# A change to a kernel

A Trainium2 kernel in raw Bass. Each change is traced through the code before it is run; then its result is given, and at the end why.

## The inputs

From the reference program:

~~~python
kernel_name = 'mk_perceiver_d2_seqx_r2_5f44da'
~~~

The reference program's inputs, by name, type and shape:

~~~text
x: float32 [1, 256, 512]
ctx_1024: float32 [1, 25088, 512]
L0_xattn_W: float32 [512, 1024]
L0_xattn_b: float32 [512]
L0_attn_Wqkv: float32 [1536, 512]
L0_attn_bqkv: float32 [1536]
L0_attn_Wo: float32 [512, 512]
L0_attn_bo: float32 [512]
L0_ffn_gate_w: float32 [16, 512]
L0_ffn_gate_bias: float32 [16]
L0_ffn_w1: float32 [16, 384, 512]
L0_ffn_w2: float32 [16, 512, 384]
L0_ffn_w3: float32 [16, 384, 512]
L0_ffn_ws1: float32 [384, 512]
L0_ffn_ws2: float32 [512, 384]
L0_ffn_ws3: float32 [384, 512]
L1_xattn_Wq: float32 [512, 512]
L1_xattn_bq: float32 [512]
L1_xattn_Wk: float32 [512, 512]
L1_xattn_bk: float32 [512]
L1_xattn_Wv: float32 [512, 512]
L1_xattn_bv: float32 [512]
L1_xattn_Wo: float32 [512, 512]
L1_xattn_bo: float32 [512]
L1_attn_w_qkv: float32 [512, 1536]
L1_attn_b_qkv: float32 [1536]
L1_attn_w_o: float32 [512, 512]
L1_attn_b_o: float32 [512]
L1_ffn_gate_w: float32 [512, 8]
L1_ffn_gate_b: float32 [8]
L1_ffn_w1: float32 [8, 512, 2048]
L1_ffn_b1: float32 [8, 2048]
L1_ffn_w2: float32 [8, 2048, 512]
L1_ffn_b2: float32 [8, 512]
L1_ffn_ln_g: float32 [512]
L1_ffn_ln_b: float32 [512]
~~~

## The kernel

This version passes the check below. Parts that the changes do not touch are left out, as marked.

~~~python
from contextlib import ExitStack
import numpy as np
import concourse.bass as bass
from concourse import mybir
P = 128
F32 = mybir.dt.float32
F32R = mybir.dt.float32r
ALU = mybir.AluOpType
ACT = mybir.ActivationFunctionType
AX = mybir.AxisListType
D = 512
NC = 4
NCTX = 25088
GT = 256
NG = NCTX // GT
NT = NCTX // P
NCH = 4 * NT
H = 16
SCALE = float(1.0 / np.sqrt(np.float32(32.0)))
NEG = -1.0e30
C_L0Q, C_L0K, C_L1XQ, C_L1XK, C_L1AQ, C_L1AK = 0, 4, 8, 12, 16, 20
R_L0X, R_L0V, R_L0O, R_XV, R_XO, R_AV, R_AO = range(7)
BSLOT = [0, 1, 2, 3, 0, 1, 2]
# ... lines 24 to 40 left out
    def matmul(self, *a, **k):
        return "matmul", a, k
    def transpose(self, *a, **k):
        return "transpose", a, k
    def activation(self, *a, **k):
        return "activation", a, k
    def tensor_tensor(self, *a, **k):
        return "tensor_tensor", a, k
    def tensor_scalar(self, *a, **k):
        return "tensor_scalar", a, k
    def scalar_tensor_tensor(self, *a, **k):
        return "scalar_tensor_tensor", a, k
    def tensor_reduce(self, *a, **k):
        return "tensor_reduce", a, k
    def tensor_copy(self, *a, **k):
        return "tensor_copy", a, k
    def reciprocal(self, *a, **k):
        return "reciprocal", a, k
    def memset(self, *a, **k):
        return "memset", a, k
# ... lines 61 to 66 left out
    def dma_start(self, *a, **k):
        return "dma_start", a, k
class Queues:
# ... lines 70 to 74 left out
    def op(self, eng, fn, *waits, inc=True):
        waits = [w for w in waits if w is not None]
        if self.chained and eng in ("act", "dve", "pool") and self.n[eng]:
            waits.append((eng, self.n[eng]))
        need = []
        for s, v in waits:
            if self.seen[eng].get(s, 0) < v:
                self.seen[eng][s] = v
                need.append((s, v))
        if inc:
            self.n[eng] += 1
        self.q[eng].append((need, fn(Noted()), eng if inc else None, 1))
        return (eng, self.n[eng])
    def dma(self, fn, sem, *waits):
        need = []
        for s, v in [w for w in waits if w is not None]:
            if self.seen["sp"].get(s, 0) < v:
                self.seen["sp"][s] = v
                need.append((s, v))
        self.n[sem] = self.n.get(sem, 0) + 16
        self.q["sp"].append((need, fn(Noted()), sem, 16))
        return (sem, self.n[sem])
    def play(self, eng, e, sems):
        for need, (name, args, kw), sem, by in self.q[eng]:
            for s, v in need:
                e.wait_ge(sems[s], v)
            ins = CALLS[name](e, args, kw)
            if sem is not None:
                ins.then_inc(sems[sem], by)
def build(nc, a):
    K = Queues()
# ... lines 106 to 119 stand in the diff
        BC = sb("BC", [P, 24])
        ident = sb("ident", [P, P])
        mask0 = sb("mask0", [P, 384])
        mask1 = sb("mask1", [P, 256])
        lt = sb("lt", [P, 256])
        st = sb("st", [P, 2, 6])
        mv = sb("mv", [P, 2, 2])
        rstd = sb("rstd", [P, 2])
# ... lines 128 to 135 stand in the diff
        m_x = dma(lambda e: e.dma_start(X[:, :, :], a["x"]), "d_x")
        m_wkv = dma(lambda e: e.dma_start(WA[:, 0:4096], a["wkv"]), "d_wa")
        m_bc = dma(lambda e: e.dma_start(BC[:, :], a["bcol"]), "d_bc")
        def load_bias(r, *w):
            s = BSLOT[r]
# ... lines 141 to 147 stand in the diff
                                             fill=1.0, base=0, pattern=[[-1, P]], channel_multiplier=1))
        op("pool", lambda e: e.memset(mask0[:, :], 0.0))
        op("pool", lambda e: e.affine_select(out=mask0[:, 0:128], in_=mask0[:, 0:128], compare_op=ALU.is_ge,
                                             fill=NEG, base=0, pattern=[[-1, P]], channel_multiplier=1))
        op("pool", lambda e: e.affine_select(out=mask0[:, 128:256], in_=mask0[:, 128:256], compare_op=ALU.is_ge,
                                             fill=NEG, base=-1, pattern=[[1, P]], channel_multiplier=-1))
        op("pool", lambda e: e.affine_select(out=mask0[:, 256:384], in_=mask0[:, 256:384], compare_op=ALU.is_ge,
                                             fill=NEG, base=0, pattern=[[-1, P]], channel_multiplier=1))
        op("pool", lambda e: e.memset(mask1[:, :], 0.0))
        for w in range(2):
            op("pool", lambda e, w=w: e.memset(mask1[0:64, 128 * w + 64:128 * w + 128], NEG))
            op("pool", lambda e, w=w: e.memset(mask1[64:128, 128 * w:128 * w + 64], NEG))
        op("pool", lambda e: e.memset(lt[:, :], 1.0))
        op("pool", lambda e: e.affine_select(out=lt[:, :].rearrange("p (a b) -> p a b", a=16),
# ... lines 162 to 168 stand in the diff
            m_wsplit = op("dve", lambda e, m=m: e.tensor_tensor(
                WKV[:, 2 * m + 1, :, :], wraw[:, m], WKV[:, 2 * m, :, :].bitcast(F32), ALU.subtract), m_wkv, hi)
        m_wl0 = dma(lambda e: e.dma_start(WA[:, :], a["l0a"]), "d_wa", m_wsplit)
        NP1 = NG // 2
        sums = small[:, 0:4 * NG]
        m_red = []
# ... lines 175 to 189 stand in the diff
            for i in range(2):
                op("dve", lambda e, i=i: e.bn_stats(st[:, i, :], X[:, i, :]), *w)
                m = op("dve", lambda e, i=i: e.bn_aggr(mv[:, i, :], st[:, i, :]))
            op("pool", lambda e: e.tensor_scalar(rstd[:, :], mv[:, :, 1], 1e-5, None, ALU.add), m)
            m = op("pool", lambda e: e.tensor_tensor(rstd[:, :], rstd[:, :], half[:, :], ALU.pow))
            for i in range(2):
                m = op("dve", lambda e, i=i: e.tensor_scalar(
                    XN[:, i, :], X[:, i, :], mv[:, i, 0:1], rstd[:, i:i + 1], ALU.subtract, ALU.mult), m)
            return m
        def transpose_to(dst, src, m_src, *w, roll=0, unroll=0):
            for c in range(NC):
# ... lines 201 to 204 left out
                if c % 2:
                    b = c // 2
                    d = dst[:, 2 * b:2 * b + 2, :]
                    s = bank(b).rearrange("p (c i) -> p c i", c=2)
                    if not roll:
                        out = op("act" if b else "dve", lambda e, d=d, s=s, b=b: (
                            e.activation(d, s, ACT.Copy) if b else e.tensor_copy(d, s)), m)
                    else:
                        op("dve", lambda e, d=d, s=s: e.tensor_copy(d[:, :, 0:256 - roll], s[:, :, roll:256]), m)
                        out = op("dve", lambda e, d=d, s=s: e.tensor_copy(d[:, :, 256 - roll:256], s[:, :, 0:roll]))
                    if not b:
                        first = out
# ... lines 217 to 228 stand in the diff
                                                      start=(c == 0), stop=False), *m_xt, m_l0x, inc=False)
            for c in range(NC):
                m = op("pe", lambda e, i=i, c=c: e.matmul(bank(2 + i), SBC[:, c, :], w0[:, 1, c, :],
# ... lines 232 to 248 stand in the diff
            su = small[:, 16:48].rearrange("p (h i) -> p h i", i=2)
            rc = small[:, 48:80].rearrange("p (h i) -> p h i", i=2)
            m = layernorm(XN, last("pe"))
            m_xt = transpose_to(XT, XN, m, roll=roll)
            for m8 in range(8):
                b = 2 + m8 // 2
                o = 256 * (m8 % 2)
                for c in range(NC):
                    m = op("pe", lambda e, m8=m8, c=c, b=b, o=o: e.matmul(
                        bank(b, o, 256), wq[:, c, 128 * m8:128 * m8 + 128], XT[:, c, :],
                        start=(c == 0), stop=(c == NC - 1)), *m_xt, m_w, inc=(c == NC - 1))
                if m8 % 2:
                    for z in (m8 - 1, m8):
                        oz = 256 * (z % 2)
                        if z < 4:
                            m_q = op("dve", lambda e, z=z, b=b, oz=oz: e.tensor_scalar(
                                QT[:, z, :], bank(b, oz, 256), BC[:, cq + z:cq + z + 1], SCALE, ALU.add, ALU.mult),
                                m, m_bc)
                        else:
                            m_q = op("dve", lambda e, z=z, b=b, oz=oz: e.tensor_scalar(
# ... lines 269 to 277 left out
            for i in range(2):
                m_xb = op("dve", lambda e, i=i: e.tensor_tensor(X[:, i, :], X[:, i, :], BI[:, BSLOT[ro], :], ALU.add),
# ... lines 280 to 282 left out
            m_ex = {}
# ... lines 284 to 328 left out
            m = op("dve", lambda e: e.reciprocal(rc, su), m_ex[3])
            for i in range(2):
                m = op("dve", lambda e, i=i: e.tensor_tensor(
                    AT[:, i, :].rearrange("p (h d) -> p h d", h=H), bank(6 + i).rearrange("p (h d) -> p h d", h=H),
                    rc[:, :, i].unsqueeze(2).to_broadcast([P, H, 32]), ALU.mult), m_pvs[15])
            m_at = transpose_to(ATT, AT, m, m_sm[3], roll=(256 - roll) % 256)
            for i in range(2):
                for c in range(NC):
                    m = op("pe", lambda e, i=i, c=c: e.matmul(
                        bank(2 + i), ATT[:, c, 128 * i:128 * i + 128], wo[:, c, :],
# ... lines 339 to 348 stand in the diff
            for x in range(n):
                vv = v[:, x * E:(x + 1) * E]
                o = vv.unsqueeze(1).to_broadcast([P, E, E])
                s = vv.unsqueeze(2).to_broadcast([P, E, E])
                l = lt[:, :].rearrange("p (a b) -> p a b", a=16)[:, 0:E, 0:E]
                op("dve", lambda e, x=x, o=o, s=s: e.tensor_tensor(g[:, x], o, s, ALU.is_equal))
                op("dve", lambda e, x=x, l=l: e.tensor_tensor(g[:, x], g[:, x], l, ALU.mult), m_const)
# ... lines 356 to 362 stand in the diff
        m_gw = dma(lambda e: e.dma_start(small[:, 0:80], a["l0g"]), "d_g", last("dve"), last("act"))
        m_xt = transpose_to(XT, XNF, m)
        comb = small[:, 80:112].rearrange("p (i n) -> p i n", i=2)
        sc, v, rk, t16 = small[:, 112:128], small[:, 128:144], small[:, 144:160], small[:, 160:176]
        gs, gm, t1 = small[:, 176:180], small[:, 180:184], small[:, 184:185]
        tmp = small[:, 768:1024]
        for i in range(2):
            for c in range(NC):
                m = op("pe", lambda e, i=i, c=c: e.matmul(bank(3, 16 * i, 16), XT[:, c, 128 * i:128 * i + 128],
                                                          gw[:, c, :], start=(c == 0), stop=(c == NC - 1)),
                       *m_xt, m_gw, inc=(c == NC - 1))
        m_gate = m
        for i in range(2):
# ... lines 376 to 383 left out
            gmb = gm.unsqueeze(2).to_broadcast([P, 4, 4])
            v4 = v.rearrange("p (g a) -> p g a", g=4)
            t4 = t16.rearrange("p (g a) -> p g a", g=4)
            op("dve", lambda e: e.tensor_tensor(v4, v4, gmb, ALU.mult))
            op("dve", lambda e: e.tensor_scalar(t4, gmb, -1.0, 1.0e30, ALU.add, ALU.mult))
            op("dve", lambda e: e.tensor_tensor(v, v, t16, ALU.add))
            ranks(rk, v, 16, tmp)
            op("dve", lambda e: e.tensor_scalar(t16, rk, 4.0, None, ALU.is_lt))
            op("dve", lambda e: e.tensor_tensor(t16, t16, sc, ALU.mult))
            op("dve", lambda e: e.tensor_reduce(t1, t16, axis=AX.X, op=ALU.add))
# ... lines 394 to 452 stand in the diff
        for g in range(3):
# ... lines 454 to 472 stand in the diff
        m_pro = last("dve")
        K.chained = False
        nm = small[:, 0:16].rearrange("p (b s) -> p b s", b=4)
        su = small[:, 16:32].rearrange("p (b s) -> p b s", b=4)
# ... lines 477 to 492 stand in the diff
                    n += 1
                    m = op("pe", lambda e, wh=wh, xh=xh, c=c, n=n: e.matmul(
                        bank(4, 0, GT), WKV[:, wh, c, 128 * ch:128 * ch + 128], CTX[:, b, xh, c, :],
                        start=(n == 1), stop=(n == 12)), m_lo[g], m_klo.get(m_kprev[0]), inc=(n == 12))
# ... lines 497 to 512 stand in the diff
                m = op("pe", lambda e, xh=xh, wh=wh, c=c, n=n: e.matmul(
                    bank(5), CTX[:, b, xh, c, j:j + 128], WKV[:, 2 + wh, c, :],
                    start=(n == 0), stop=(n == 11)), m_lo[g], m_vev.get(t - 1), inc=(n == 11))
            if half:
                m_vp[t] = m
        def evac_v(t):
            m_vev[t] = op("dve", lambda e: e.tensor_tensor(V[:, t % 2, :], bank(5), BI[:, BSLOT[R_XV], :], ALU.add),
                          m_vp[t], m_vs.get(4 * (t - 2) + 3), m_bi[R_XV])
        def scores(k):
            t, c = k // 4, k % 4
# ... lines 523 to 532 stand in the diff
            pb = 2 * (k % 2)
            m_mx[k] = op("dve", lambda e: e.tensor_reduce(
                nm[:, b, :].rearrange("p (a s) -> p a s", a=2),
                PB[:, pb:pb + 2, :].rearrange("p a (s i) -> p a s i", s=2), axis=AX.X, op=ALU.max, negate=True),
                m_s[k], m_ex.get(k - 4))
            for s in range(4):
                m = op("act", lambda e, s=s: e.activation(
                    EE[:, b, s, :], bank(pb + s // 2, 256 * (s % 2), 256), ACT.Exp, bias=nm[:, b, s:s + 1],
                    accum_out=su[:, b, s:s + 1]), m_mx[k], m_pv.get(k - 4), m_rc.get(k - 4), inc=(s == 3))
            m_ex[k] = m
        def scale_v(k):
            b, t, c = k % 4, k // 4, k % 4
            m_rc[k] = op("dve", lambda e: e.reciprocal(rc[:, b, :], su[:, b, :]), m_ex[k], m_vs.get(k - 4))
            m_vs[k] = op("pool", lambda e: e.tensor_tensor(
                VS[:, b, :].rearrange("p (s d) -> p s d", s=4),
                V[:, t % 2, 128 * c:128 * c + 128].rearrange("p (s d) -> p s d", s=4),
                rc[:, b, :].unsqueeze(2).to_broadcast([P, 4, 32]), ALU.mult), m_rc[k], m_pv.get(k - 4), m_vev[t])
        def mix(k):
            t, c, b = k // 4, k % 4, k % 4
            for s in range(4):
                m = op("pe", lambda e, s=s: e.matmul(
                    PB[32 * s:32 * s + 32, 6 + c // 2, 256 * (c % 2):256 * (c % 2) + 256],
                    VS[:, b, 32 * s:32 * s + 32], EE[:, b, s, :],
# ... lines 556 to 570 stand in the diff
            g, tt = t // 2, t % 2
            scores(k)
            softmax(k)
            if k >= 1:
# ... lines 575 to 593 stand in the diff
        mix(NCH - 2)
        mix(NCH - 1)
        K.chained = True
        m = m_pv[NCH - 1]
        for b in range(2):
            m2 = op("act" if b else "dve", lambda e, b=b: (
                e.activation(OT[:, 2 * b:2 * b + 2, :].rearrange("p c i -> p (c i)"), bank(6 + b), ACT.Copy) if b
                else e.tensor_copy(OT[:, 0:2, :].rearrange("p c i -> p (c i)"), bank(6))), m)
        m1 = last("dve")
        for i in range(2):
# ... lines 604 to 632 stand in the diff
            for c in range(NC):
                m = op("pe", lambda e, i=i, c=c: e.matmul(bank(3, 8 * i, 8), XT[:, c, 128 * i:128 * i + 128],
                                                          gw[:, c, :], start=(c == 0), stop=(c == NC - 1)),
                       *m_xt, m_b1, inc=(c == NC - 1))
        comb = small[:, 80:96].rearrange("p (i n) -> p i n", i=2)
        lg, rk, t8, mxv, sv = small[:, 112:120], small[:, 120:128], small[:, 128:136], small[:, 136:137], small[:, 137:138]
        m_gate = m
        for i in range(2):
            op("dve", lambda e, i=i: e.tensor_tensor(lg, bank(3, 8 * i, 8), gbb, ALU.add), m_gate, last("act"))
            op("dve", lambda e: e.tensor_scalar(lg, lg, 1.0 / 0.9, None, ALU.mult))
            ranks(rk, lg, 8, tmp[:, 0:64])
            m = op("dve", lambda e: e.tensor_reduce(mxv, lg, axis=AX.X, op=ALU.max, negate=True))
            m = op("act", lambda e: e.activation(t8, lg, ACT.Exp, bias=mxv), m)
            op("dve", lambda e: e.tensor_scalar(rk, rk, 2.0, None, ALU.is_lt))
            op("dve", lambda e: e.tensor_tensor(t8, t8, rk, ALU.mult), m)
# ... lines 648 to 696 stand in the diff
        down1(127)
        K.chained = True
        for i in range(2):
            op("dve", lambda e, i=i: e.bn_stats(st[:, i, :], ACC[:, i, :]))
            m = op("dve", lambda e, i=i: e.bn_aggr(mv[:, i, :], st[:, i, :]))
        op("pool", lambda e: e.tensor_scalar(rstd[:, :], mv[:, :, 1], 1e-5, None, ALU.add), m)
        m = op("pool", lambda e: e.tensor_tensor(rstd[:, :], rstd[:, :], half[:, :], ALU.pow))
        for i in range(2):
            op("dve", lambda e, i=i: e.tensor_scalar(
                ACC[:, i, :], ACC[:, i, :], mv[:, i, 0:1], rstd[:, i:i + 1], ALU.subtract, ALU.mult), m)
            op("dve", lambda e, i=i: e.tensor_tensor(ACC[:, i, :], ACC[:, i, :], lng, ALU.mult), m_ln)
            op("dve", lambda e, i=i: e.tensor_tensor(ACC[:, i, :], ACC[:, i, :], lnb, ALU.add))
            m2 = op("dve", lambda e, i=i: e.tensor_tensor(X[:, i, :], X[:, i, :], ACC[:, i, :], ALU.add))
        m_out = dma(lambda e: e.dma_start(a["out"], X[:, :, :]), "d_out", m2)
        sems = {}
        for s in K.n:
            if s != "sp":
                sems[s] = ctx.enter_context(nc.semaphore("s_" + s))
        block = ctx.enter_context(nc.Block())
        @block.sync
        def _(e):
# ... lines 718 to 720 left out
        def _(e):
            K.play("pe", e, sems)
        @block.scalar
        def _(e):
            K.play("act", e, sems)
        @block.vector
        def _(e):
            K.play("dve", e, sems)
        @block.gpsimd
        def _(e):
            K.play("pool", e, sems)
def layout(inp):
# ... lines 733 to 741 left out
    ctx = f["ctx_1024"].reshape(NG, GT, NC, P).transpose(0, 3, 2, 1).reshape(NG, P, NC * GT)
# ... lines 743 to 746 left out
    w1 = np.concatenate([f["L0_ffn_w1"], f["L0_ffn_ws1"][None]])
    w2 = np.concatenate([f["L0_ffn_w2"], f["L0_ffn_ws2"][None]])
    w3 = np.concatenate([f["L0_ffn_w3"], f["L0_ffn_ws3"][None]])
    l0f = np.stack([flat(rows(w1[e].T), rows(w3[e].T), rows(w2[e].T)) for e in range(17)])
    l1f = []
# ... lines 752 to 785 left out
~~~

## The check

Each version is built for the chip and then run in the instruction-level simulator with its race detector on. The run must end, and the outputs must be finite and agree with the reference within bounds. A version can fail by a data race, a semaphore race, a deadlock, NaN or inf, wrong values, a read of memory that it has not written, or a refusal by the build. The simulator fills memory that was never written with NaN and refuses most reads of bytes that still belong to an earlier tile.

## Change 1, to the kernel above

~~~diff
--- before.py
+++ after.py
@@ -106,14 +106,8 @@
     op, dma = K.op, K.dma
     ctx = ExitStack()
     with ctx:
-        def sb(name, shape, dt=F32):
-            return ctx.enter_context(nc.sbuf_tensor(name, shape, dt))
-        WKV = sb("WKV", [P, 4, NC, D], F32R)
-        CTX = sb("CTX", [P, 2, 2, NC, GT], F32R)
-        KHL = sb("KHL", [P, 2, 2, NC, GT], F32R)
-        QB = sb("QB", [P, 2, NC, 4, 256], F32R)
-        WB = sb("WB", [P, 13824])
-        WA = sb("WA", [P, 8192])
+        def sb(name, shape, dt=F32, over=None):
+            return (over or ctx).enter_context(nc.sbuf_tensor(name, shape, dt))
         X = sb("X", [P, 2, D])
         XT = sb("XT", [P, NC, 256])
         BI = sb("BI", [P, 4, D])
@@ -128,8 +122,11 @@
         half = sb("half", [P, 2])
         small = sb("small", [P, 1024])
         PB = ctx.enter_context(nc.psum_tensor("PB", [P, 8, 512], F32))
-        def wb(o, n):
-            return WB[:, o:o + n]
+        kv_life, life = ExitStack(), ExitStack()
+        WKV = sb("WKV", [P, 4, NC, D], F32R, kv_life)
+        WA = sb("WA", [P, 8192], over=life)
+        W0 = sb("W0", [P, 4096], over=life)
+        AR = sb("AR", [P, 10752], over=life)
         def bank(b, o=0, n=512):
             return PB[:, b, o:o + n]
         K.chained = True
@@ -141,7 +138,7 @@
             return dma(lambda e: e.dma_start(BI[:, s, :], a["brow"][r:r + 1, :].to_broadcast([P, D])),
                        f"d_bi{s}", *w)
         m_bi = {r: load_bias(r) for r in (R_L0X, R_L0V, R_L0O, R_XV)}
-        m_l0x = dma(lambda e: e.dma_start(wb(8192, 4096), a["l0x"]), "d_w0")
+        m_l0x = dma(lambda e: e.dma_start(W0[:, :], a["l0x"]), "d_w0")
         op("pool", lambda e: e.memset(half[:, :], -0.5))
         op("pool", lambda e: e.memset(ident[:, :], 0.0))
         op("pool", lambda e: e.affine_select(out=ident[:, :], in_=ident[:, :], compare_op=ALU.not_equal,
@@ -162,7 +159,7 @@
                                              in_=lt[:, :].rearrange("p (a b) -> p a b", a=16),
                                              compare_op=ALU.is_gt, fill=0.0, base=0,
                                              pattern=[[1, 16], [-1, 16]], channel_multiplier=0))
-        m_const = op("pool", lambda e: e.memset(QB[:, :, :, :, :].bitcast(F32), 0.0))
+        m_const = (op("pool", lambda e: e.memset(small[:, 1000:1024], 0.0)))
         wraw = WA[:, 0:4096].rearrange("p (m c n) -> p m c n", m=2, c=NC)
         for m in range(2):
             hi = op("act", lambda e, m=m: e.activation(WKV[:, 2 * m, :, :], wraw[:, m], ACT.Copy), m_wkv)
@@ -175,15 +172,15 @@
         for n in range(NP1):
             r = n % 4
             m = dma(lambda e, n=n, r=r: e.dma_start(
-                wb(2048 * r, 2048).rearrange("p (g f) -> p g f", g=2),
+                AR[:, 2048 * r:2048 * r + 2048].rearrange("p (g f) -> p g f", g=2),
                 a["ctx"][2 * n:2 * n + 2].rearrange("g p f -> p g f")), f"d_c{r}",
                 m_red[n - 4] if n >= 4 else None)
             m_red.append(op("dve", lambda e, n=n, r=r: e.tensor_reduce(
-                sums[:, 8 * n:8 * n + 8], wb(2048 * r, 2048).rearrange("p (g f) -> p g f", f=GT),
+                sums[:, 8 * n:8 * n + 8], AR[:, 2048 * r:2048 * r + 2048].rearrange("p (g f) -> p g f", f=GT),
                 axis=AX.X, op=ALU.add), m))
         csum = small[:, 400:404]
         op("dve", lambda e: e.tensor_reduce(csum, sums.rearrange("p (g c) -> p c g", c=NC), axis=AX.X, op=ALU.add))
-        SBC = wb(0, 512).rearrange("p (c i) -> p c i", c=NC)
+        SBC = AR[:, 0:512].rearrange("p (c i) -> p c i", c=NC)
         m_sbc = op("dve", lambda e: e.tensor_scalar(SBC, csum.unsqueeze(2).to_broadcast([P, NC, P]),
                                                     1.0 / NCTX, None, ALU.mult))
         def layernorm(XN, *w):
@@ -217,12 +214,12 @@
             return [first, out]
         def last(eng):
             return (eng, K.n[eng])
-        XN = wb(12288, 1024).rearrange("p (i n) -> p i n", i=2)
+        XN = AR[:, 9728:10752].rearrange("p (i n) -> p i n", i=2)
         m = layernorm(XN, m_x)
         m_xt = transpose_to(XT, XN, m)
         for i in range(2):
             m_xb = op("dve", lambda e, i=i: e.tensor_tensor(X[:, i, :], X[:, i, :], BI[:, 0, :], ALU.add), m_bi[R_L0X])
-        w0 = wb(8192, 4096).rearrange("p (m c n) -> p m c n", m=2, c=NC)
+        w0 = W0[:, :].rearrange("p (m c n) -> p m c n", m=2, c=NC)
         for i in range(2):
             for c in range(NC):
                 op("pe", lambda e, i=i, c=c: e.matmul(bank(2 + i), XT[:, c, 128 * i:128 * i + 128], w0[:, 0, c, :],
@@ -232,17 +229,17 @@
                                                           start=False, stop=(c == NC - 1)), m_sbc, inc=(c == NC - 1))
             m_xr = op("dve", lambda e, i=i: e.tensor_tensor(X[:, i, :], X[:, i, :], bank(2 + i), ALU.add), m)
         m_bi[R_XO] = load_bias(R_XO, m_xb)
-        def self_attention(cq, ck, rv, ro, m_w, mask, blocks, roll):
+        def self_attention(WA, AR, cq, ck, rv, ro, m_w, mask, blocks, roll):
             NB = len(blocks)
             W = 128 * NB
-            XN = wb(9728, 1024).rearrange("p (i n) -> p i n", i=2)
-            QT = wb(0, 1024).rearrange("p (c i) -> p c i", c=NC)
-            KT = wb(1024, 1024).rearrange("p (c i) -> p c i", c=NC)
-            V = wb(2048, 1024).rearrange("p (i n) -> p i n", i=2)
-            SM = wb(3072, 2 * 4 * W).rearrange("p (b s w) -> p b s w", b=2, s=4)
-            PT = wb(6144, 4 * W).rearrange("p (s w) -> p s w", s=4)
-            AT = wb(7680, 1024).rearrange("p (i n) -> p i n", i=2)
-            ATT = wb(8704, 1024).rearrange("p (c i) -> p c i", c=NC)
+            XN = AR[:, 9728:9728 + 1024].rearrange("p (i n) -> p i n", i=2)
+            QT = AR[:, 0:0 + 1024].rearrange("p (c i) -> p c i", c=NC)
+            KT = AR[:, 1024:1024 + 1024].rearrange("p (c i) -> p c i", c=NC)
+            V = AR[:, 2048:2048 + 1024].rearrange("p (i n) -> p i n", i=2)
+            SM = AR[:, 3072:3072 + 2 * 4 * W].rearrange("p (b s w) -> p b s w", b=2, s=4)
+            PT = AR[:, 6144:6144 + 4 * W].rearrange("p (s w) -> p s w", s=4)
+            AT = AR[:, 7680:7680 + 1024].rearrange("p (i n) -> p i n", i=2)
+            ATT = AR[:, 8704:8704 + 1024].rearrange("p (c i) -> p c i", c=NC)
             wq = WA[:, 0:6144].rearrange("p (c n) -> p c n", c=NC)
             wo = WA[:, 6144:8192].rearrange("p (c n) -> p c n", c=NC)
             nm = small[:, 0:8].rearrange("p (s i) -> p s i", i=2)
@@ -339,10 +336,10 @@
                         start=(c == 0), stop=(c == NC - 1)), *m_at, inc=(c == NC - 1))
                 op("dve", lambda e, i=i: e.tensor_tensor(X[:, i, :], X[:, i, :], bank(2 + i), ALU.add), m)
             return m_xb
-        m_xb = self_attention(C_L0Q, C_L0K, R_L0V, R_L0O, m_wl0, mask0, [(0, 0), (1, 0), (1, 1)], 0)
+        m_xb = self_attention(WA, AR, C_L0Q, C_L0K, R_L0V, R_L0O, m_wl0, mask0, [(0, 0), (1, 0), (1, 1)], 0)
         m_bi[R_AV] = load_bias(R_AV, m_xb)
         m_bi[R_AO] = load_bias(R_AO, m_xb)
-        m_wl1 = dma(lambda e: e.dma_start(WA[:, :], a["l1a"]), "d_wa", last("pe"))
+        life.close()
         def ranks(dst, v, E, tmp, n=1):
             g = tmp.rearrange("p (g a b) -> p g a b", g=n, a=E)
             t = small[:, 512:512 + n * E * E].rearrange("p (g a b) -> p g a b", g=n, a=E)
@@ -356,7 +353,13 @@
                 op("dve", lambda e, x=x, o=o, s=s: e.tensor_tensor(t[:, x], o, s, ALU.is_gt))
                 op("dve", lambda e, x=x: e.tensor_tensor(g[:, x], g[:, x], t[:, x], ALU.add))
                 op("dve", lambda e, x=x: e.tensor_reduce(dst[:, x * E:(x + 1) * E], g[:, x], axis=AX.X, op=ALU.add))
-        XNF = wb(12544, 1024).rearrange("p (i n) -> p i n", i=2)
+        life = ExitStack()
+        WF = sb("WF", [P, 2, 3, 1536], over=life)
+        WS = sb("WS", [P, 2, 3, 2, 1536], F32R, life)
+        XS = sb("XS", [P, 2, NC, 256], F32R, life)
+        HS = sb("HS", [P, 2, 3, 2, 256], F32R, life)
+        HF = sb("HF", [P, 2, 3, 256], over=life)
+        XNF = WF[:, 1, 0:2, :].rearrange("p m n -> p (m n)")[:, 0:1024].rearrange("p (i n) -> p i n", i=2)
         gw = small[:, 0:64].rearrange("p (c n) -> p c n", c=NC)
         m = layernorm(XNF, last("pe"))
         gb = small[:, 64:80]
@@ -394,59 +397,93 @@
             op("dve", lambda e: e.tensor_scalar(t1, t1, 1e-20, None, ALU.add))
             op("dve", lambda e: e.reciprocal(t1, t1))
             op("dve", lambda e, i=i: e.tensor_scalar(comb[:, i, :], t16, t1, 2.5, ALU.mult, ALU.mult))
-        ring = lambda r: wb(4608 * r, 4608).rearrange("p (m f) -> p m f", m=3)
-        hT = wb(10240, 1536).rearrange("p (r k i) -> p r k i", r=2, k=3)
-        sg = wb(11776, 768).rearrange("p (k i) -> p k i", k=3)
-        m_free, m_y, m_acc, m_h = {}, {}, {}, {}
+        split_xt = lambda XS: (
+            op("dve", lambda e: e.tensor_copy(XS[:, 0], XT[:, :, :]), *m_xt),
+            op("dve", lambda e: e.tensor_tensor(XS[:, 1], XT[:, :, :], XS[:, 0].bitcast(F32), ALU.subtract)))[1]
+        m_xs = split_xt(XS)
         m_start = [last("pe"), last("dve"), last("act")]
         K.chained = False
-        def up0(x):
+        m_hf, m_free, m_acc, m_h, m_w, m_sp, m_dn, m_up = ({} for _ in range(8))
+        def load0(x):
+            m_w[x] = dma(lambda e: e.dma_start(WF[:, x % 2].rearrange("p m f -> p (m f)"), a["l0f"][x]),
+                         f"d_f{x % 2}", m_sp.get((x - 2, 2)), *m_start)
+        def split0(x, m):
             r = x % 2
-            m_w = dma(lambda e, x=x, r=r: e.dma_start(wb(4608 * r, 4608), a["l0f"][x]), f"d_f{r}",
-                      m_free.get(x - 2), *m_start)
-            w1 = ring(r)[:, 0, :].rearrange("p (c n) -> p c n", c=NC)
-            w3 = ring(r)[:, 1, :].rearrange("p (c n) -> p c n", c=NC)
+            hi = op("act", lambda e: e.activation(WS[:, r, m, 0, :], WF[:, r, m, :], ACT.Copy), m_w[x],
+                    (m_up if m < 2 else m_dn).get(x - 2), *m_start)
+            m_sp[x, m] = op("dve", lambda e: e.tensor_tensor(
+                WS[:, r, m, 1, :], WF[:, r, m, :], WS[:, r, m, 0, :].bitcast(F32), ALU.subtract), hi)
+            if m == 2 and x + 2 < 17:
+                load0(x + 2)
+        def up0(x, k):
+            r, n = x % 2, 3 * x + k
+            for u in range(2):
+                q = 0
+                for wh, xh in ((0, 0), (0, 1), (1, 0)):
+                    w = WS[:, r, u, wh, :].rearrange("p (c n) -> p c n", c=NC)
+                    for c in range(NC):
+                        q += 1
+                        m = op("pe", lambda e, w=w, c=c, xh=xh, q=q, u=u: e.matmul(
+                            bank(k, 256 * u, 256), w[:, c, 128 * k:128 * k + 128], XS[:, xh, c, :],
+                            start=(q == 1), stop=(q == 12)), m_sp[x, u], m_hf.get(n - 3), m_xs, inc=(u == 1 and q == 12))
+            m_up[x] = m
+            ms = op("act", lambda e: e.activation(HF[:, 0, k, :], bank(k, 0, 256), ACT.Silu), m, m_hf.get(n - 3),
+                    *m_start)
+            m_hf[n] = op("dve", lambda e: e.tensor_tensor(
+                HF[:, 1, k, :], HF[:, 0, k, :], bank(k, 256, 256), ALU.mult), ms, m_h.get(n - 3))
+            hi = op("dve", lambda e: e.tensor_copy(HS[:, r, k, 0, :], HF[:, 1, k, :]), m_hf[n], m_dn.get(x - 2))
+            m_h[n] = op("pool", lambda e: e.tensor_tensor(
+                HS[:, r, k, 1, :], HF[:, 1, k, :], HS[:, r, k, 0, :].bitcast(F32), ALU.subtract), hi)
+        def down0(x, i):
+            r = x % 2
+            b = 4 + 2 * r + i
+            steps = [(hh, wh, k) for k in range(3) for hh, wh in ((0, 0), (0, 1), (1, 0))]
+            for q, (hh, wh, k) in enumerate(steps):
+                w = WS[:, r, 2, wh, :].rearrange("p (k n) -> p k n", k=3)
+                m = op("pe", lambda e, hh=hh, w=w, k=k, q=q: e.matmul(
+                    bank(b), HS[:, r, k, hh, 128 * i:128 * i + 128], w[:, k, :], start=(q == 0), stop=(q == 8)),
+                    m_h[3 * x + k], m_sp[x, 2], m_acc.get((x - 2, i)), inc=(q == 8))
+            s = comb[:, i, x:x + 1] if x < 16 else 1.0
+            m_acc[x, i] = op("dve", lambda e: e.scalar_tensor_tensor(
+                out=X[:, i, :], in0=bank(b), scalar=s, in1=X[:, i, :], op0=ALU.mult, op1=ALU.add),
+                m, m_acc.get((x - 1, i)), *m_start)
+            m_dn[x] = m
+        load0(0)
+        load0(1)
+        for m in range(3):
+            split0(0, m)
+        for x in range(17):
             for k in range(3):
-                n = 3 * x + k
-                for u, w in enumerate((w1, w3)):
-                    for c in range(NC):
-                        m = op("pe", lambda e, u=u, w=w, c=c, k=k: e.matmul(
-                            bank(k, 256 * u, 256), w[:, c, 128 * k:128 * k + 128], XT[:, c, :],
-                            start=(c == 0), stop=(c == NC - 1)), m_w, m_h.get(n - 3), inc=(u == 1 and c == NC - 1))
-                ms = op("act", lambda e, k=k: e.activation(sg[:, k, :], bank(k, 0, 256), ACT.Silu), m, m_h.get(n - 3),
-                        *m_start)
-                m_h[n] = op("dve", lambda e, k=k, r=r: e.tensor_tensor(
-                    hT[:, r, k, :], sg[:, k, :], bank(k, 256, 256), ALU.mult), ms, m_free.get(x - 2))
-        def down0(x):
-            r = x % 2
-            w2 = ring(r)[:, 2, :].rearrange("p (k n) -> p k n", k=3)
-            for i in range(2):
-                b = 4 + 2 * r + i
-                for k in range(3):
-                    m = op("pe", lambda e, i=i, k=k, b=b, r=r, w2=w2: e.matmul(
-                        bank(b), hT[:, r, k, 128 * i:128 * i + 128], w2[:, k, :], start=(k == 0), stop=(k == 2)),
-                        m_h[3 * x + k], m_acc.get((x - 2, i)), inc=(k == 2))
-                s = comb[:, i, x:x + 1] if x < 16 else 1.0
-                m_acc[x, i] = op("dve", lambda e, i=i, b=b, s=s: e.scalar_tensor_tensor(
-                    out=X[:, i, :], in0=bank(b), scalar=s, in1=X[:, i, :], op0=ALU.mult, op1=ALU.add),
-                    m, m_acc.get((x - 1, i)), *m_start)
-            m_free[x] = m
-        for x in range(17):
-            up0(x)
-            if x:
-                down0(x - 1)
-        down0(16)
+                up0(x, k)
+                if x + 1 < 17:
+                    split0(x + 1, k)
+                if x and k:
+                    down0(x - 1, k - 1)
+        down0(16, 0)
+        down0(16, 1)
         K.chained = True
-        raw = lambda r: wb(1024 * r, 1024)
-        V = wb(3072, 1024).rearrange("p (b n) -> p b n", b=2)
-        VS = wb(4096, 512).rearrange("p (b n) -> p b n", b=4)
-        EE = wb(4608, 4096).rearrange("p (b s i) -> p b s i", b=4, s=4)
-        OT = wb(8704, 1024).rearrange("p (c i) -> p c i", c=NC)
-        wq = wb(9728, 2048).rearrange("p (c n) -> p c n", c=NC)
-        wo = wb(11776, 2048).rearrange("p (c n) -> p c n", c=NC)
-        XNX = wb(4608, 1024).rearrange("p (i n) -> p i n", i=2)
-        m_end = [last("pe"), last("dve"), last("act")]
-        m_wx = dma(lambda e: e.dma_start(wb(9728, 4096), a["l1x"]), "d_w0", *m_end)
+        life.close()
+        life = ExitStack()
+        CTX = sb("CTX", [P, 3, 2, NC, GT], F32R, life)
+        KHL = sb("KHL", [P, 2, 2, NC, GT], F32R, life)
+        STK = sb("STK", [P, 2, 4, NC, GT], F32R, life)
+        QS = sb("QS", [P, 4, NC, 256], F32R, life)
+        RAW = sb("RAW", [P, 3, NC * GT], over=life)
+        V = sb("V", [P, 2, D], over=life)
+        VS = sb("VS", [P, 4, P], over=life)
+        EE = sb("EE", [P, 4, 4, 256], over=life)
+        OT = sb("OT", [P, NC, 256], over=life)
+        WO = sb("WO", [P, NC, D], over=life)
+        raw = lambda r: RAW[:, r, :]
+        wq = EE[:, 0:2].rearrange("p b s i -> p (b s i)").rearrange("p (c n) -> p c n", c=NC)
+        XNX = EE[:, 2].rearrange("p s i -> p (s i)").rearrange("p (i n) -> p i n", i=2)
+        qf = EE[:, 3].rearrange("p c i -> p (c i)")
+        QHL = KHL
+        wo = WO
+        m_end = [last("pe"), last("dve"), last("act"), last("pool")]
+        m_wx = dma(lambda e: e.dma_start(wq, a["l1x"][:, 0:2048].rearrange("p (c n) -> p c n", c=NC)), "d_w0", *m_end)
+        m_wo = dma(lambda e: e.dma_start(WO[:, :, :], a["l1x"][:, 2048:4096].rearrange("p (c n) -> p c n", c=NC)),
+                   "d_x", *m_end)
         m_raw, m_lo = {}, {}
         def load_ctx(g):
             m_raw[g] = dma(lambda e: e.dma_start(raw(g % 3), a["ctx"][g]), f"d_c{g % 3}", m_lo.get(g - 3), *m_end)
@@ -454,19 +491,25 @@
             load_ctx(g)
         m = layernorm(XNX, *m_end)
         m_xt = transpose_to(XT, XNX, m)
-        qf = OT
         for c4 in range(NC):
             for c in range(NC):
                 m = op("pe", lambda e, c=c, c4=c4: e.matmul(
                     bank(2 + c4, 0, 256), wq[:, c, 128 * c4:128 * c4 + 128], XT[:, c, :],
                     start=(c == 0), stop=(c == NC - 1)), *m_xt, m_wx, inc=(c == NC - 1))
-            op("dve", lambda e, c4=c4: e.tensor_scalar(
-                qf[:, c4, :], bank(2 + c4, 0, 256), BC[:, C_L1XQ + c4:C_L1XQ + c4 + 1], SCALE, ALU.add, ALU.mult), m)
+            m = op("dve", lambda e, c4=c4: e.tensor_scalar(
+                qf[:, 256 * c4:256 * c4 + 256], bank(2 + c4, 0, 256), BC[:, C_L1XQ + c4:C_L1XQ + c4 + 1], SCALE,
+                ALU.add, ALU.mult), m)
+        hl = [KHL[:, 0, h].rearrange("p c j -> p (c j)") for h in range(2)]
+        op("dve", lambda e: e.tensor_copy(hl[0], qf))
+        m = op("dve", lambda e: e.tensor_tensor(hl[1], qf, hl[0].bitcast(F32), ALU.subtract))
+        def stack(dst, src, kinds, sem, *w):
             for s in range(4):
-                q = slice(32 * s, 32 * s + 32)
-                op("dve", lambda e, c4=c4, s=s, q=q: e.tensor_copy(QB[q, 0, c4, s, :], qf[q, c4, :]), m_const)
-                m_q = op("dve", lambda e, c4=c4, s=s, q=q: e.tensor_tensor(
-                    QB[q, 1, c4, s, :], qf[q, c4, :], QB[q, 0, c4, s, :].bitcast(F32), ALU.subtract))
+                for q in range(4):
+                    m = dma(lambda e, s=s, q=q: e.dma_start(
+                        dst[32 * q:32 * q + 32, s, :, :].bitcast(F32),
+                        src[32 * s:32 * s + 32, kinds[q], :, :].bitcast(F32)), sem, *w)
+            return m
+        m_q = stack(QS, KHL[:, 0], (0, 0, 1, 1), "d_q", m)
         for i in range(2):
             op("dve", lambda e, i=i: e.tensor_tensor(X[:, i, :], X[:, i, :], BI[:, BSLOT[R_XO], :], ALU.add),
                m_bi[R_XO])
@@ -477,16 +520,16 @@
         rc = small[:, 32:48].rearrange("p (b s) -> p b s", b=4)
         m_khi, m_klo, m_kp, m_vp, m_vev, m_vs, m_ex, m_mx, m_rc, m_pv, m_s = ({} for _ in range(11))
         def split_ctx(g):
-            b = g % 2
+            b = g % 3
             hi = op("dve", lambda e: e.tensor_copy(CTX[:, b, 0, :, :].rearrange("p c j -> p (c j)"), raw(g % 3)),
-                    m_raw[g], m_vp.get(2 * (g - 2) + 1), m_kp.get((g - 2, 3)))
+                    m_raw[g], m_vp.get(2 * (g - 3) + 1), m_kp.get((g - 3, 3)))
             m_lo[g] = op("pool", lambda e: e.tensor_tensor(
                 CTX[:, b, 1, :, :].rearrange("p c j -> p (c j)"), raw(g % 3),
                 CTX[:, b, 0, :, :].rearrange("p c j -> p (c j)").bitcast(F32), ALU.subtract), hi)
             if g + 3 < NG:
                 load_ctx(g + 3)
         def project_k(g, ch):
-            b = g % 2
+            b = g % 3
             n = 0
             for wh, xh in ((0, 0), (0, 1), (1, 0)):
                 for c in range(NC):
@@ -497,16 +540,20 @@
             m_kp[g, ch] = m
             m_kprev[0] = (g, ch)
         m_kprev = [None]
+        m_stk = {}
+        def stack_k(g):
+            m_stk[g] = stack(STK[:, g % 2], KHL[:, g % 2], (0, 1, 0, 1), f"d_s{g % 2}", m_klo[g, 3],
+                             m_s.get(8 * (g - 2) + 7))
         def evac_k_hi(g, ch):
             m_khi[g, ch] = op("act", lambda e: e.activation(
                 KHL[:, g % 2, 0, ch, :], bank(4, 0, GT), ACT.Identity, bias=BC[:, C_L1XK + ch:C_L1XK + ch + 1]),
-                m_kp[g, ch])
+                m_kp[g, ch], m_stk.get(g - 2), m_q)
         def evac_k_lo(g, ch):
             m_klo[g, ch] = op("dve", lambda e: e.scalar_tensor_tensor(
                 out=KHL[:, g % 2, 1, ch, :], in0=bank(4, 0, GT), scalar=BC[:, C_L1XK + ch:C_L1XK + ch + 1],
                 in1=KHL[:, g % 2, 0, ch, :].bitcast(F32), op0=ALU.add, op1=ALU.subtract), m_khi[g, ch])
         def project_v(t, half):
-            g, b, j = t // 2, (t // 2) % 2, 128 * (t % 2)
+            g, b, j = t // 2, (t // 2) % 3, 128 * (t % 2)
             steps = [(xh, wh, c) for xh, wh in ((0, 0), (0, 1), (1, 0)) for c in range(NC)]
             for n in range(6 * half, 6 * half + 6):
                 xh, wh, c = steps[n]
@@ -523,10 +570,9 @@
             g, b, j = t // 2, (t // 2) % 2, 128 * (t % 2)
             for s in range(4):
                 o = bank(2 * (k % 2) + s // 2, 256 * (s % 2), 256)
-                for n, (kh, qh) in enumerate(((0, 0), (0, 1), (1, 0))):
-                    m = op("pe", lambda e, o=o, kh=kh, qh=qh, s=s, n=n: e.matmul(
-                        o, KHL[:, b, kh, c, j:j + 128], QB[:, qh, c, s, :], start=(n == 0), stop=(n == 2)),
-                        m_klo[g, c], m_ex.get(k - 2), m_pro, inc=(s == 3 and n == 2))
+                m = op("pe", lambda e, o=o, s=s: e.matmul(
+                    o, STK[:, b, s, c, j:j + 128], QS[:, s, c, :], start=True, stop=True),
+                    m_stk[g], m_ex.get(k - 2), m_pro, m_q, inc=(s == 3))
             m_s[k] = m
         def softmax(k):
             b = k % 4
@@ -556,15 +602,17 @@
                     start=(t == 0 and c % 2 == 0), stop=(t == NT - 1), skip_group_check=True),
                     m_vs[k], m_ex[k], inc=(s == 3))
             m_pv[k] = m
-        split_ctx(0)
-        for ch in range(4):
-            project_k(0, ch)
-            evac_k_hi(0, ch)
-            evac_k_lo(0, ch)
+        for g in range(2):
+            split_ctx(g)
+            for ch in range(4):
+                project_k(g, ch)
+                evac_k_hi(g, ch)
+                evac_k_lo(g, ch)
+            stack_k(g)
         project_v(0, 0)
         project_v(0, 1)
         evac_v(0)
-        split_ctx(1)
+        split_ctx(2)
         lo_due = []
         for k in range(NCH):
             t, c = k // 4, k % 4
@@ -575,19 +623,21 @@
                 scale_v(k - 1)
             for due in lo_due:
                 evac_k_lo(*due)
+            if k % 8 == 7 and g + 2 < NG:
+                stack_k(g + 2)
             lo_due = []
             if c % 2 == 0:
-                if g + 1 < NG:
+                if g + 2 < NG:
                     ch = 2 * tt + c // 2
-                    project_k(g + 1, ch)
-                    evac_k_hi(g + 1, ch)
-                    lo_due.append((g + 1, ch))
+                    project_k(g + 2, ch)
+                    evac_k_hi(g + 2, ch)
+                    lo_due.append((g + 2, ch))
             elif t + 1 < NT:
                 project_v(t + 1, c // 2)
                 if c == 3:
                     evac_v(t + 1)
-                    if tt == 0 and g + 2 < NG:
-                        split_ctx(g + 2)
+                    if tt == 0 and g + 3 < NG:
+                        split_ctx(g + 3)
             if k >= 2:
                 mix(k - 2)
         scale_v(NCH - 1)
@@ -604,29 +654,44 @@
             for c in range(NC):
                 m = op("pe", lambda e, i=i, c=c: e.matmul(
                     bank(2 + i), OT[:, c, 128 * i:128 * i + 128], wo[:, c, :],
-                    start=(c == 0), stop=(c == NC - 1)), m1, m2, m_wx, m_ex[NCH - 1], inc=(c == NC - 1))
+                    start=(c == 0), stop=(c == NC - 1)), m1, m2, m_wo, m_ex[NCH - 1], inc=(c == NC - 1))
             op("dve", lambda e, i=i: e.tensor_tensor(X[:, i, :], X[:, i, :], bank(2 + i), ALU.add), m)
-        self_attention(C_L1AQ, C_L1AK, R_AV, R_AO, m_wl1, mask1, [(0, 0), (1, 1)], 64)
+        life.close()
+        kv_life.close()
+        life = ExitStack()
+        RW = sb("RW", [P, 3, 4096], over=ctx)
+        WL = sb("WL", [P, 8192], over=life)
+        AL = sb("AL", [P, 10752], over=life)
+        m_wl1 = dma(lambda e: e.dma_start(WL[:, :], a["l1a"]), "d_wa", last("pe"), last("dve"), last("act"),
+                    last("pool"))
+        m_wf, m_done, m_sp = {}, {}, {}
+        NPC = 32
+        def load_piece(n, *w):
+            m_wf[n] = dma(lambda e: e.dma_start(RW[:, n % 3, :], a["l1f"][n]), f"d_f{n % 3}",
+                          m_sp.get((n - 3, 1)), *w)
+        for n in range(3):
+            load_piece(n, m_wl1)
+        self_attention(WL, AL, C_L1AQ, C_L1AK, R_AV, R_AO, m_wl1, mask1, [(0, 0), (1, 1)], 64)
         m_end = [last("pe"), last("dve"), last("act")]
-        XNM = WA[:, 0:1024].rearrange("p (i n) -> p i n", i=2)
-        lng, lnb = WA[:, 1024:1536], WA[:, 1536:2048]
-        b2 = WA[0:8, 2048:2560]
-        b1 = WA[:, 2560:2688]
-        gw = WA[:, 2688:2720].rearrange("p (c n) -> p c n", c=NC)
-        gbb = WA[:, 2720:2728]
-        pT = WA[0:8, 2816:3072].rearrange("p (i n) -> p i n", i=2)
-        m_ln = dma(lambda e: e.dma_start(WA[:, 1024:2048].rearrange("p (a n) -> p a n", a=2),
-                                         a["lngb"].unsqueeze(0).to_broadcast([P, 2, D])), "d_w0", *m_end)
+        life.close()
+        life = ctx
+        WS1 = sb("WS1", [P, 2, 2, 2, 2048], F32R, life)
+        XS1 = sb("XS1", [P, 2, NC, 256], F32R, life)
+        HS1 = sb("HS1", [P, 4, 2, 256], F32R, life)
+        HF1 = sb("HF1", [P, 4, 256], over=life)
+        LN = sb("LN", [P, 2, D], over=life)
+        MS = sb("MS", [P, 1024], over=life)
+        ACC = sb("ACC", [P, 2, D], over=life)
+        XNM = sb("XNM", [P, 2, D], over=life)
+        lng, lnb = LN[:, 0], LN[:, 1]
+        b2 = MS[0:8, 0:512]
+        b1 = MS[:, 512:640]
+        gw = MS[:, 640:672].rearrange("p (c n) -> p c n", c=NC)
+        gbb = MS[:, 672:680]
+        pT = MS[0:8, 768:1024].rearrange("p (i n) -> p i n", i=2)
+        m_ln = dma(lambda e: e.dma_start(LN[:, :, :], a["lngb"].unsqueeze(0).to_broadcast([P, 2, D])), "d_w0", *m_end)
         m_b2 = dma(lambda e: e.dma_start(b2, a["b2"]), "d_x", *m_end)
-        m_b1 = dma(lambda e: e.dma_start(WA[:, 2560:2728], a["l1g"]), "d_g", *m_end)
-        m_wf = {}
-        m_done = {}
-        NPC = 32
-        def load_piece(n):
-            m_wf[n] = dma(lambda e: e.dma_start(wb(4096 * (n % 3), 4096), a["l1f"][n]), f"d_f{n % 3}",
-                          m_done.get(n - 3), *m_end)
-        for n in range(3):
-            load_piece(n)
+        m_b1 = dma(lambda e: e.dma_start(MS[:, 512:680], a["l1g"]), "d_g", *m_end)
         m = layernorm(XNM, *m_end)
         m_xt = transpose_to(XT, XNM, m)
         for i in range(2):
@@ -648,49 +713,67 @@
             op("dve", lambda e: e.tensor_reduce(sv, t8, axis=AX.X, op=ALU.add))
             op("dve", lambda e: e.reciprocal(sv, sv))
             m_cb = op("dve", lambda e, i=i: e.tensor_scalar(comb[:, i, :], t8, sv, None, ALU.mult))
-        ACC = WA[:, 3072:4096].rearrange("p (i n) -> p i n", i=2)
         for i in range(2):
             m = op("pe", lambda e, i=i: e.transpose(PB[0:8, 2, 128 * i:128 * i + 128], comb[:, i, :], ident[:, :]), m_cb)
         m = op("dve", lambda e: e.tensor_copy(pT, PB[0:8, 2, 0:256].rearrange("p (i n) -> p i n", i=2)), m)
         for i in range(2):
             m2 = op("pe", lambda e, i=i: e.matmul(bank(4 + i), pT[:, i, :], b2, start=True, stop=True), m, m_b2)
             op("dve", lambda e, i=i: e.tensor_copy(ACC[:, i, :], bank(4 + i)), m2, *m_end)
-        hT = wb(12288, 1024).rearrange("p (r i) -> p r i", r=4)
-        m_start = [last("dve")]
+        m_xs = split_xt(XS1)
+        m_start = [last("dve"), last("act"), last("pe")]
         K.chained = False
-        m_g, m_dn, m_acc = {}, {}, {}
+        m_g, m_h, m_dn, m_up, m_acc = {}, {}, {}, {}, {}
+        def split1(n, w):
+            src = RW[:, n % 3, 2048 * w:2048 * w + 2048]
+            for p in range(2):
+                z = slice(1024 * p, 1024 * p + 1024)
+                hi = op("act", lambda e, z=z: e.activation(WS1[:, n % 2, w, 0, z], src[:, z], ACT.Copy), m_wf[n],
+                        (m_dn if w else m_up).get(4 * (n - 2) + 3), *m_start)
+                m_sp[n, w] = op("dve", lambda e, z=z: e.tensor_tensor(
+                    WS1[:, n % 2, w, 1, z], src[:, z], WS1[:, n % 2, w, 0, z].bitcast(F32), ALU.subtract), hi)
+            if w and n + 3 < NPC:
+                load_piece(n + 3)
         def up1(n):
             pc, f = n // 4, n % 4
-            e_ = n // 16
-            w1 = wb(4096 * (pc % 3), 2048).rearrange("p (c n) -> p c n", c=NC)
-            for c in range(NC):
-                m = op("pe", lambda e, c=c, f=f, n=n, w1=w1: e.matmul(
-                    bank(n % 4, 0, 256), w1[:, c, 128 * f:128 * f + 128], XT[:, c, :],
-                    start=(c == 0), stop=(c == NC - 1)), m_wf[pc], m_g.get(n - 4), *m_start, inc=(c == NC - 1))
-            m_g[n] = op("act", lambda e, n=n: e.activation(
-                hT[:, n % 4, :], bank(n % 4, 0, 256), ACT.Gelu, bias=b1[:, n:n + 1]), m, m_dn.get(n - 4), *m_start)
+            q = 0
+            for wh, xh in ((0, 0), (0, 1), (1, 0)):
+                w1 = WS1[:, pc % 2, 0, wh, :].rearrange("p (c n) -> p c n", c=NC)
+                for c in range(NC):
+                    q += 1
+                    m = op("pe", lambda e, c=c, w1=w1, xh=xh, q=q: e.matmul(
+                        bank(n % 4, 0, 256), w1[:, c, 128 * f:128 * f + 128], XS1[:, xh, c, :],
+                        start=(q == 1), stop=(q == 12)), m_sp[pc, 0], m_g.get(n - 4), m_xs, *m_start, inc=(q == 12))
+            m_up[n] = m
+            m_g[n] = op("act", lambda e: e.activation(
+                HF1[:, n % 4, :], bank(n % 4, 0, 256), ACT.Gelu, bias=b1[:, n:n + 1]), m, m_h.get(n - 4), *m_start)
+            hi = op("dve", lambda e: e.tensor_copy(HS1[:, n % 4, 0, :], HF1[:, n % 4, :]), m_g[n], m_dn.get(n - 4))
+            m_h[n] = op("pool", lambda e: e.tensor_tensor(
+                HS1[:, n % 4, 1, :], HF1[:, n % 4, :], HS1[:, n % 4, 0, :].bitcast(F32), ALU.subtract), hi)
         def down1(n):
             pc, f = n // 4, n % 4
-            e_, fc = n // 16, n % 16
-            w2 = wb(4096 * (pc % 3) + 2048, 2048).rearrange("p (f n) -> p f n", f=4)
+            x, fc = n // 16, n % 16
             for i in range(2):
-                b = 4 + 2 * (e_ % 2) + i
-                m = op("pe", lambda e, i=i, f=f, n=n, w2=w2, b=b: e.matmul(
-                    bank(b), hT[:, n % 4, 128 * i:128 * i + 128], w2[:, f, :], start=(fc == 0), stop=(fc == 15)),
-                    m_g[n], m_acc.get((e_ - 2, i)), inc=(i == 1))
+                b = 4 + 2 * (x % 2) + i
+                for q, (hh, wh) in enumerate(((0, 0), (0, 1), (1, 0))):
+                    w2 = WS1[:, pc % 2, 1, wh, :].rearrange("p (f n) -> p f n", f=4)
+                    m = op("pe", lambda e, i=i, b=b, q=q, hh=hh, w2=w2: e.matmul(
+                        bank(b), HS1[:, n % 4, hh, 128 * i:128 * i + 128], w2[:, f, :],
+                        start=(fc == 0 and q == 0), stop=(fc == 15 and q == 2)),
+                        m_h[n], m_sp[pc, 1], m_acc.get((x - 2, i)), inc=(i == 1 and q == 2))
             m_dn[n] = m
-            if f == 3:
-                m_done[pc] = m
-                if pc + 3 < NPC:
-                    load_piece(pc + 3)
             if fc == 15:
                 for i in range(2):
-                    b = 4 + 2 * (e_ % 2) + i
-                    m_acc[e_, i] = op("dve", lambda e, i=i, b=b, e_=e_: e.scalar_tensor_tensor(
-                        out=ACC[:, i, :], in0=bank(b), scalar=comb[:, i, e_:e_ + 1], in1=ACC[:, i, :],
-                        op0=ALU.mult, op1=ALU.add), m, m_acc.get((e_ - 1, i)), *m_start)
+                    b = 4 + 2 * (x % 2) + i
+                    m_acc[x, i] = op("dve", lambda e, i=i, b=b: e.scalar_tensor_tensor(
+                        out=ACC[:, i, :], in0=bank(b), scalar=comb[:, i, x:x + 1], in1=ACC[:, i, :],
+                        op0=ALU.mult, op1=ALU.add), m, m_acc.get((x - 1, i)), *m_start)
+        split1(0, 0)
+        split1(0, 1)
         for n in range(128):
             up1(n)
+            pc, f = n // 4, n % 4
+            if pc + 1 < NPC and f in (1, 2):
+                split1(pc + 1, f - 1)
             if n >= 2:
                 down1(n - 2)
         down1(126)
~~~

### Trace

1. The diff, hunk by hunk.
 - `sb` takes an `over` stack. CTX, KHL, QB and WB leave the fixed set; WKV goes to `kv_life`, and WA, W0 and AR to `life`.
 - `l0x` moves to W0, the `m_const` memset to `small[:, 1000:1024]`, and the context-sum ring and SBC to AR.
 - `self_attention` takes WA and AR as arguments; `life.close()` follows it.
 - Expert phase: WF, WS, XS, HS, HF; hi/lo splits through `load0`, `split0`, `up0`, `down0`; semaphores d_f0 and d_f1; banks 0-2 and 4-7.
 - Cross attention: CTX with three slots, STK, QS, RAW, WO; DMA stacking on d_q, d_s0, d_s1; one matmul per score tile.
 - Last layer: RW, WL, AL, then WS1, XS1, HS1, HF1, LN, MS, ACC, XNM; `split1`, `up1`, `down1`.

2. Space, in bytes per partition. The fixed tensors sum to 24752, and WKV adds 32768, giving 57520. Phase one adds 32768+16384+43008, reaching 149680. The expert phase adds 36864+73728+8192+12288+6144 = 137216, reaching 194736. Cross attention adds 24576+16384+32768+16384+12288+4096+2048+16384+4096+8192 = 137216, also 194736. The final set is 24752+49152+102400 = 176304. All lie well below the about 208 KiB that the Trainium skill's SBUF page gives as usable.

3. Phase one. The AR ring uses columns 0 to 8191, with XN at 9728 to 10751, so they are disjoint. SBC overwrites slot 0 only after the DVE has consumed every reduction in its chain. `small[:, 1000:1024]` is written by Pool before its own `rstd` ops, and the DVE waits on those in `layernorm` before `ranks` uses `tmp`. Chained Pool order closes this.

4. Hand-over to the expert phase. Does anything still read the old WA or AR when XNF is written? `layernorm(XNF, last("pe"))` holds the DVE behind the last matmul of self-attention, whose inputs needed the ACT and DVE evacuations. XNF lies in WF slot 1, and `load0(1)` waits `*m_start`, which includes PE after the transposes. `split_xt` waits `*m_xt`. These are ordered.

5. `load0(x)` waits `m_sp.get((x - 2, 2))`, the last DVE read of that WF slot. That DVE read itself followed ACT's `hi`, which followed `m_w`. The slot is free when refilled.

6. `split0(x, m)` writes `WS[:, r, m, 0, :]` on ACT and waits `(m_up if m < 2 else m_dn).get(x - 2)`. For m = 0 and 1, `split0(x+1, 0)` runs in iteration x, and `m_up[x-1]` was last set by `up0(x-1, 2)`, the final read of the w1 and w3 copies. Those two are covered.

7. For m = 2, which matmul does `m_dn[x-2]` name at that moment? `down0(x, i)` ends with `m_dn[x] = m` for each i, so after i = 0 it names only the first half. Loop order by hand, x = 1:
 - k=0: `up0(1,0)`, `split0(2,0)`.
 - k=1: `up0(1,1)`, `split0(2,1)`, `down0(0,0)`, which sets `m_dn[0]`.
 - k=2: `up0(1,2)`, `split0(2,2)`, then `down0(0,1)`.
 `split0(2,2)` therefore picks up the increment of `down0(0,0)`. `down0(0,1)` has not yet been emitted.

8. Which bytes? `split0(2,2)` has r = 0 and writes `WS[:, 0, 2, 0, :]` on ACT, then `WS[:, 0, 2, 1, :]` on DVE. `down0(0,1)` also has r = 0 and reads `WS[:, r, 2, wh, :]` for wh 0 and 1. It is the same memory, holding expert 0's w2, to be replaced by expert 2's.

9. Is there another edge? `down0(0,1)` on PE waits `m_h[0..2]`, `m_sp[0, 2]` and `m_acc.get((-2, 1))`, which is None. None of these relates to expert 2's split. In the other direction, ACT's `hi` waits `m_w[2]` (whose DMA waited `m_sp[0,2]`), `m_dn[0]` (i = 0 only) and `m_start`. The ACT instruction in front, Silu of `up0(1,2)`, waits for PE through `up0(1,2)`, which precedes `down0(0,1)` in the PE queue. So nothing on ACT implies that `down0(0,1)` has finished. `K.chained = False` here, and the engines are independent processors ordered only by semaphores, as the Trainium skill's architecture page states. The DVE half waits only on `hi`. The pair is unordered.

10. A middle trip, x = 8: `split0(9,2)` waits `m_dn[7]`, set by `down0(7,0)`, then `down0(7,1)` reads slot 1. It repeats. At x = 15 `split0(16,2)` conflicts with `down0(14,1)`. At x = 16 there is no split, so the last trip is clean.

11. HS: `hi` in `up0(x, k)` waits `m_dn.get(x - 2)`. Both halves of `down0(x-2)` were emitted in iteration x-1, so the entry names i = 1. HF slots wait on `m_hf` and `m_h` three back. Both are covered.

12. Cross attention. `stack_k(g)` waits `m_klo[g, 3]` and `m_s.get(8 * (g - 2) + 7)`; at k % 8 == 7 that klo has just been emitted and `scores(k)` is recorded. `evac_k_hi` waits `m_stk.get(g - 2)` and `m_q`. Each group's 16 DMAs total 256 on its semaphore, the wait takes the full total, and the next group starts only after the scores that used it. `split_ctx(g+3)` finds `m_vp[2g+1]` and `m_kp[g,3]` set. The four K/Q pairings hi·hi, lo·hi, hi·lo, lo·lo fill 128 contraction rows. QS is written in all rows, so the dropped zero fill leaves no gap.

13. STK and QS are F32R tensors filled through `bitcast(F32)` DMAs. The bits come from KHL, already written as F32R, and dtypes agree on both sides, so there is no cast on the SP queue.

14. Last layer. `split1(pc+1, 1)` runs at n = 4pc+2 and waits `m_dn[4pc-1]`. `down1(4pc-1)` was emitted at n = 4pc+1 and sets `m_dn` after both halves. Here the pattern of step 7 does not recur. RW loads wait `m_wl1`, which itself follows all four compute engines.

15. Weighing: space, stacking and the last layer close. The unordered pair of steps 7 to 9 is met in the first layer's experts, at x = 1, and no printed wait orders it on any schedule. Whatever the values come out as, the race detector should report ACT's write of `WS[:, 0, 2, 0, :]` against PE's reads in `down0(0,1)`. The expected result is a failure by data race.

Verdict before the run: it fails with a data race (chance of passing: 4 in 100).

### Result

The version failed with a data race.

~~~text
RaceCondition: Single-core race (core 0)
WRITE(WS) without proper synchronization with prior op READ(WS) which is PE instruction #388, but this WRITE is only synchronized with PE instructions through #385.
Prior Instruction I-2688 :  PE Matmult out=[dt.float32@PB_set+2560:[[4096, 128], [1, 512]]] in=[dt.float32r@WS_set+6144:[[18432, 128], [1, 512]], dt.float32r@HS_set+384:[[3072, 128], [1, 128]]] start_tensor_calc=False stop_tensor_calc=False tile_size=(128, 128) tile_position=(0, 0) 
Current Instruction I-22740 : ACT Activation out=[dt.float32r@WS_set+6144:[[18432, 128], [1, 1536]]] in=[dt.float32@WF_set+3072:[[9216, 128], [1, 1536]], 0, 1, 0] func=ActivationFunctionType.Copy  update:S[s_act]++1
~~~

## Trying a fix

Steps 7 to 9 found it. PB+2560 is bank 5 and HS+384 is k=0, hh=1, i=1, so PE #388 belongs to `down0(0, 1)`; the write stops at #385, the end of `down0(0, 0)`. WS+6144 is the w2 slot, rewritten by `split0(2, 2)`.

~~~diff
--- before.py
+++ after.py
@@ -456,8 +456,8 @@
             for k in range(3):
                 up0(x, k)
+                if x and k:
+                    down0(x - 1, k - 1)
                 if x + 1 < 17:
                     split0(x + 1, k)
-                if x and k:
-                    down0(x - 1, k - 1)
         down0(16, 0)
         down0(16, 1)
~~~

With `down0(x - 1, 1)` emitted first, `split0(x + 1, 2)` takes an `m_dn[x - 1]` that names the second half, for every x. No PE wait of that half depends on the later split, so no cycle arises, and space is unchanged. The `split1` order already has its full count. A fault in cross attention or the last layer may still have been hidden, but the waits recounted there close. Chance of passing: 84 in 100.

The patched version passed the check.

The pass confirms that the order was the fault; the patched version was not run on a chip. The patch cures it: the lookup now finds the second half's mark. The try's "#385, the end of `down0(0, 0)`" is false: `up0(1, 2)`, with 24 matmuls, stands between the halves, so #385 is its last matmul. At k = 1 the move was not needed and puts the `m_acc` update ahead of the split on DVE.

## Why change 1 failed

The deciding rule is in the code: a wait covers what its dictionary entry named when it was looked up, not what the entry names later.

Before the change, `m_free[x] = m` stood after the loop over `i`, and `down0` ran whole, so the ring's reload in `up0` always found the mark of both halves.

A chip is exposed too: the Trainium skill's architecture page says that engines run in parallel and that unsynced access to one memory is a real hazard.

The trace in hindsight. Steps 7 to 9 decided it and hold, as do the trips of step 10; step 9 also names the Silu of `up0(1,2)` as ACT's last tie to PE. The byte totals 149680, 194736 and 176304 recount correctly, and so do the lookups in steps 11, 12 and 14. The passing run of the patched version settles, for the simulator, the doubts on space, stacking, F32R bitcasts and the last layer, since the repair leaves those lines alone.

To carry over. Where a hand-written scheduler keeps a dictionary of completion marks that a multi-part consumer overwrites part by part, run the interleaved loop by hand and check that each lookup guarding a buffer's reuse is emitted after the last part that touches that buffer, or that another wait orders that part before the reuse.
